# A change to a kernel

A Trainium2 kernel in raw Bass for eight cores. Each change is traced through the code before it is run; then its result is given, and at the end why.

## The inputs

From the reference program:

~~~python
kernel_name = 'mk_seq_postln_d1_jaxref_1024_29d540'
~~~

The reference program's inputs, by name, type and shape, before any split over the cores:

~~~text
L0_attn_x: float32 [1, 16384, 1024]
L0_attn_qkv_w: float32 [1024, 3072]
L0_attn_qkv_b: float32 [3072]
L0_attn_rq_w: float32 [1024, 256]
L0_attn_rq_b: float32 [256]
L0_attn_rkv_w: float32 [1024, 512]
L0_attn_rkv_b: float32 [512]
L0_attn_rout_w: float32 [256, 1024]
L0_attn_rout_b: float32 [1024]
L0_attn_out_w: float32 [1024, 1024]
L0_attn_out_b: float32 [1024]
L0_attn_gl_w: float32 [64, 1]
L0_attn_gr_w: float32 [64, 1]
L0_ffn_router_w: float32 [16, 1024]
L0_ffn_correction_bias: float32 [16]
L0_ffn_gate_w: float32 [16, 1024, 256]
L0_ffn_up_w: float32 [16, 1024, 256]
L0_ffn_down_w: float32 [16, 256, 1024]
L0_ffn_shared_gate_w: float32 [2048, 1024]
L0_ffn_shared_up_w: float32 [2048, 1024]
L0_ffn_shared_down_w: float32 [1024, 2048]
~~~

## The kernel

This version passes the check below. Parts that the changes do not touch are left out, as marked.

~~~python
import numpy as np
import concourse.bass as bass
import concourse.mybir as mybir
from concourse.alu_op_type import AluOpType as OP
from concourse.bass_utils import run_bass_kernel_spmd
from contextlib import ExitStack
F32 = mybir.dt.float32
BF16 = mybir.dt.bfloat16
I32 = mybir.dt.int32
U32 = mybir.dt.uint32
AF = mybir.ActivationFunctionType
AXX = mybir.AxisListType.X
NEGF = -1e9
NT = 79
def R3(a):
    return a.rearrange("(n p) m -> p n m", p=128)
INPUTS = [("x_all", [16384, 1024]), ("x_own", [2048, 1024]),
          ("x_halo", [128, 1024]), ("qkv_w", [1024, 3072]),
          ("rq_w", [1024, 256]), ("rkv_w", [1024, 512]),
          ("rout_w", [256, 1024]), ("out_w", [1024, 1024]),
          ("router_wT", [1024, 16]), ("wx_in", [128, 16, 6144]),
          ("gu_in", [128, 16, 2048]), ("sdw_in", [128, 16384]), ("ident_in", [128, 128]),
# ... lines 23 to 30 left out
SCRATCH = [("local_sp", [128, 8, 2048], BF16), ("y1_sp", [16, 128, 1024], F32),
           ("hs_sp", [16, 128, 16, 128], BF16),
           ("xs_sp", [NT * 128, 1024], BF16), ("ys_sp", [NT * 128, 1024], F32)]
CONSTS_SP = [("routbt", [128, 8]), ("latflag", [128, 16])]
CONSTS_GE = [("rep16", [16, 8, 128]), ("glgr", [128, 16, 16]), ("latmask", [128, 16, 64])]
# ... lines 36 to 40 left out
def declare(nc, ctx):
# ... lines 42 to 44 left out
    for nm, shp in INPUTS:
        k.d[nm] = nc.dram_tensor(nm, shp, F32, kind="ExternalInput").ap()
    for nm, shp, dt in SCRATCH:
        k.d[nm] = nc.dram_tensor(nm, shp, dt, kind="Internal").ap()
    k.d["out"] = nc.dram_tensor("out", [2048, 1024], F32, kind="ExternalOutput").ap()
    k.t = {}
    for nm, shp, dt in [("ident", [128, 128], BF16), ("corr", [128, 16], F32), ("epsv", [128, 1], F32),
                        ("routerw", [128, 8, 16], BF16), ("slotu", [128, 4, 16], U32),
                        ("wk", [128, 4, 16], F32)]:
        k.t[nm] = ctx.enter_context(nc.sbuf_tensor(nm, shp, dt))
    k.cc = ExitStack()
    for nm, shp in CONSTS_SP:
        k.t[nm] = k.cc.enter_context(nc.sbuf_tensor(nm, shp, F32))
    for nm, shp in CONSTS_GE:
        k.t[nm] = k.cc.enter_context(nc.sbuf_tensor(nm, shp, BF16))
    for nm, shp, dt in [("rq_sb", [128, 2, 2048], BF16), ("rk_bd", [128, 2, 2, 64], BF16),
                        ("rv_bd", [128, 2, 2, 64], BF16)]:
        k.t[nm] = k.cc.enter_context(nc.sbuf_tensor(nm, shp, dt))
    k.cp = ExitStack()
    for nm, shp in CONSTS_SP0:
        k.t[nm] = k.cp.enter_context(nc.sbuf_tensor(nm, shp, F32))
    for nm, shp in CONSTS_GE0:
        k.t[nm] = k.cp.enter_context(nc.sbuf_tensor(nm, shp, BF16))
    for nm, shp, dt in [("qb8", [128, 8], F32), ("rqb8", [128, 2], F32), ("pooledfm", [128, 8, 64], BF16)]:
        k.t[nm] = k.cp.enter_context(nc.sbuf_tensor(nm, shp, dt))
    k.sem = lambda nm: ctx.enter_context(nc.semaphore(nm))
    k.s_cst, k.s_gec, k.s_eps = k.sem("cst"), k.sem("gec"), k.sem("eps")
    k.s_rkvw, k.s_routw = k.sem("rkvw_ld"), k.sem("routw_ld")
    k.s_outw, k.s_routerw = k.sem("outw_ld"), k.sem("routerw_ld")
    k.s_locsp = k.sem("locsp")
    k.s_gu = [k.sem(f"gu_ld{i}") for i in range(4)]
    k.s_zfill = k.sem("zfill")
    k.lg_mm = k.sem("lg_mm")
    k.s_y1st = [k.sem(f"y1st{i}") for i in range(2)]
    return k
CST_ALL = 16 * (len(CONSTS_SP) + len(CONSTS_SP0) + 1)
GEC_ALL = 16 * (len(CONSTS_GE) + len(CONSTS_GE0) + 1)
ZFILL_ALL = 16 * 10
Y1ST_ALL = 16 * 8
KB = 1024
W0 = 229344 - 192 * KB
Y1BF_OFF = W0 + 48 * KB
GU_OFF = W0 + 80 * KB
Y1FM_OFF = W0 + 144 * KB
HST_OFF = W0 + 176 * KB
GU_GROUPS = [(0, 4), (4, 8), (8, 12), (12, 16)]
RN = 4
def proj_units(c):
    return (["q"] * 8 + (["kh"] * 8 + ["vh"] * 2 if c == 0 else []) + ["k"] * 8 + ["v"] * 8
            + ["rq"] * 2)
def pr_table():
    out, na, nd = [], 0, 0
    for c in range(4):
        for kind in proj_units(c):
            a, v = kind in ("q", "kh", "k", "rq"), kind in ("kh", "k", "vh", "v")
            na, nd = na + a, nd + v
            out.append((na if a else 0, nd if v else 0))
    for kind in ("a", "a", "a", "d", "d"):
        na, nd = na + (kind == "a"), nd + (kind == "d")
        out.append((na if kind == "a" else 0, nd if kind == "d" else 0))
    return out
def pr_base(c):
    return 0 if c == 0 else 36 + 26 * (c - 1)
def phase0(k):
    nc, d, t = k.nc, k.d, k.t
    c0 = ExitStack()
    S = lambda n, s, dt: c0.enter_context(nc.sbuf_tensor(n, s, dt))
    PS = lambda n, s, dt: c0.enter_context(nc.psum_tensor(n, s, dt))
# ... lines 113 to 147 left out
    PR = pr_table()
    act_to = lambda n: max(a for a, _ in PR[:n + 1])
    dve_to = lambda n: max(v for _, v in PR[:n + 1])
    ITER = 32 + 4
    def units_of(slot, i):
        if slot > 3:
            return []
        kinds = proj_units(slot)
        n = len(kinds)
        if slot == 0:
            return list(enumerate(kinds)) if i == 0 else []
        lo, hi = n * i // 32, n * (i + 1) // 32
        return [(j, kinds[j]) for j in range(lo, hi)] if i < 32 else []
    def gpsimd_p0(e):
        e.dma_start(out=xown[:], in_=R3(d["x_own"][0:512, :])).then_inc(s_xown, 16)
# ... lines 163 to 165 left out
        for nm_, _ in CONSTS_GE + CONSTS_GE0 + [("ident", 0)]:
# ... lines 167 to 171 left out
        for c in range(4):
# ... lines 173 to 178 left out
            if c == 3:
                e.wait_ge(s_xfm[1], 128)
                e.dma_start(out=rkvw, in_=R3(d["rkv_w"])).then_inc(k.s_rkvw, 16)
                e.dma_start(out=t["routerw"][:], in_=R3(d["router_wT"])).then_inc(k.s_routerw, 16)
            for j in range(0 if c == 0 else 16 * c + RN, min(64, 16 * c + 16 + RN)):
                if j >= RN:
                    e.wait_ge(pool_mm, j - RN + 1)
# ... lines 186 to 188 left out
        for nm_, _ in CONSTS_SP + CONSTS_SP0 + [("corr", 0)]:
            e.dma_start(out=t[nm_][:], in_=d[nm_ + "_in"]).then_inc(k.s_cst, 16)
        def turn(c):
            e.wait_ge(s_xown, 16 * (c + 1))
            if c >= 2:
                e.wait_ge(pr_mm, pr_base(c - 1))
            for tt in range(4):
                e.dma_start_transpose(out=xfm[c % 2][:, :, tt * 128:(tt + 1) * 128], in_=xown[:, tt, :]
                                      ).then_inc(s_xfm[c % 2], 16)
        def store(c):
            e.wait_ge(pv_ev, 32 * (c + 1))
            e.dma_start(out=d["local_sp"][:, :, c * 512:(c + 1) * 512], in_=local_sb[:]
                        ).then_inc(k.s_locsp, 16)
# ... lines 202 to 211 left out
    def tensor_p0(e):
        def free_pr(n):
            if n >= 2:
                a, v = PR[n - 2]
                if a:
                    e.wait_ge(pr_act, a)
                if v:
                    e.wait_ge(pr_dve, v)
        def pool_pair(j):
            e.wait_ge(s_ring[j % RN], 16 * (j // RN + 1))
            m0 = (j // 2) % 32
            for h in range(2):
                for b in range(2):
                    o = 64 * h + 32 * b
                    m = e.matmul(ps_pool[o:o + 32, :], zpool[:, 32 - m0:64 - m0],
                                 ring[:, j % RN, h, b * 512:(b + 1) * 512], start=(j == 0), stop=(j == 63))
            m.then_inc(pool_mm, 1)
        def mm8(n, out, lhs, rhs):
            free_pr(n)
            for kk in range(8):
                i = e.matmul(out, lhs(kk), rhs(kk), start=(kk == 0), stop=(kk == 7))
            i.then_inc(pr_mm, 1)
# ... lines 234 to 263 left out
        def scores(c, g):
            G = 32 * c + g
# ... lines 266 to 279 left out
        def turns(c, g):
            G = 32 * c + g
            if G >= 2:
                e.wait_ge(pT_ev, G - 1)
            e.wait_ge(nm, G + 1)
            for j in range(4):
                m = e.transpose(ps_bt[G % 2][:, j * 128:(j + 1) * 128],
                                pn_b[:, G % 3, j * 128:(j + 1) * 128], ident[:])
            m.then_inc(bt_mm, 1)
        def values(c, g):
            G = 32 * c + g
# ... lines 291 to 341 left out
    def scalar_p0(e):
# ... lines 343 to 372 left out
        def exps(c, g):
            G = 32 * c + g
            e.wait_ge(mx, G + 1)
            for hh in range(2):
                a = e.activation(out=p_b[:, G % 2, hh * 256:(hh + 1) * 256],
                                 in_=ps_sc[G % 2][:, hh * 256:(hh + 1) * 256], func=AF.Exp,
                                 bias=mn_sb[:, G % 4, hh:hh + 1], accum_out=ssum[:, G % 4, hh:hh + 1])
            a.then_inc(ex, 1)
        def take_values(c, g):
            G = 32 * c + g
            qt, f = divmod(g, 8)
            e.wait_ge(pv_mm, G + 1)
            if g == 0 and c >= 1:
                e.wait_ge(k.s_locsp, 16 * c)
            e.copy(out=local_sb[:, f, qt * 128:qt * 128 + 128], in_=ps_pv[:, 0:128]).then_inc(pv_ev, 1)
# ... lines 388 to 414 left out
    def vector_p0(e):
# ... lines 416 to 447 left out
        def tails(c):
            n = pr_base(c) - 1
            e.wait_ge(pr_act, act_to(n))
            e.wait_ge(pr_dve, dve_to(n))
            if c >= 2:
                e.wait_ge(sc_mm, 32 * (c - 2) + 8)
                e.wait_ge(pv_mm, 32 * (c - 2) + 8)
            e.tensor_copy(out=k_bd[c % 2][:, :, :, 0:128].rearrange("p a b x -> p (a b) x"),
                          in_=k_bd[(c - 1) % 2][:, :, :, 512:640].rearrange("p a b x -> p (a b) x"))
            e.tensor_copy(out=v_sb[c % 2][:, 0, :], in_=v_sb[(c - 1) % 2][:, 4, :]).then_inc(tail_cp, 1)
        def maxima(c, g):
            G = 32 * c + g
            e.wait_ge(sc_mm, G + 1)
            e.tensor_reduce(out=mn_sb[:, G % 4, :], in_=ps_sc[G % 2][:].rearrange("p (s x) -> p s x", s=2),
                            axis=AXX, op=OP.max, negate=True).then_inc(mx, 1)
        def norms(c, g):
            G = 32 * c + g
# ... lines 465 to 479 left out
        def take_turns(c, g):
            G = 32 * c + g
            e.wait_ge(bt_mm, G + 1)
            if G >= 2:
                e.wait_ge(pv_mm, G - 1)
            e.tensor_copy(out=pT_b[:, G % 2, :], in_=ps_bt[G % 2][:]).then_inc(pT_ev, 1)
# ... lines 486 to 522 left out
def gen_table():
    out, na, nd = [], 0, 0
    for c in range(4):
        for kind in ["d"] * 2 + ["a"] * 2 + ["a"] * 8 + ["a"] + ["d"] * 8:
            na, nd = na + (kind == "a"), nd + (kind == "d")
            out.append((na if kind == "a" else 0, nd if kind == "d" else 0))
    return out
GEN_CHUNK = 21
def phase1(k):
    nc, d, t = k.nc, k.d, k.t
    AT = lambda n, s, dt, off: nc.alloc_sbuf_tensor_at(n, s, dt, offset=off)
# ... lines 534 to 536 left out
    k.ps_lg = k.ctx.enter_context(nc.psum_tensor("ps_lg", [128, 512], F32))
    c1 = ExitStack()
    S = lambda n, s, dt: c1.enter_context(nc.sbuf_tensor(n, s, dt))
    PS = lambda n, s, dt: c1.enter_context(nc.psum_tensor(n, s, dt))
    outw = AT("outw", [128, 8, 1024], BF16, W0)
    localre = AT("localre", [128, 2, 8, 512], BF16, W0 + 16 * KB)
    remote = AT("remote", [128, 8, 512], BF16, W0 + 32 * KB)
    mixed = AT("mixed", [128, 8, 512], BF16, W0 + 40 * KB)
    xres = AT("xres", [128, 2, 1024], F32, HST_OFF)
    y0b = AT("y0b", [128, 2, 1024], F32, HST_OFF + 8 * KB)
    C = GU_OFF + 32 * KB
# ... lines 548 to 554 left out
    d_bf = AT("d_bf", [128, 2, 512], BF16, C + 28 * KB)
    zero = AT("zero", [128, 1024], BF16, C + 30 * KB)
    latout = S("latout", [128, 2, 512], BF16)
    lmax = S("lmax", [128, 2, 8], F32)
# ... lines 559 to 562 left out
    negm, lnv, rstd, nmr = (S(n, [128, 16], F32) for n in ("negm1", "lnv1", "rstd1", "nmr1"))
    assert nc.sbuf_base <= W0
    gen = [PS(f"gen{i}", [128, 512], F32) for i in range(3)]
    tr = [PS(f"tr1{i}", [128, 1024], BF16) for i in range(2)]
# ... lines 567 to 575 left out
    y1b_ok, y1f_ok, mix = k.sem("y1b_ok"), k.sem("y1f_ok"), k.sem("mix")
    z_ok = k.sem("z_ok")
    GEN = gen_table()
    act_of = lambda n: max(a for a, _ in GEN[:n + 1])
# ... lines 580 to 584 left out
    TR_ORDER = []
# ... lines 586 to 594 left out
    def gpsimd_p1(e):
        e.dma_start(out=routw[:], in_=R3(d["rout_w"])).then_inc(k.s_routw, 16)
        e.dma_start(out=outw[:], in_=R3(d["out_w"])).then_inc(k.s_outw, 16)
        for i, (j0, j1) in enumerate(GU_GROUPS[:2]):
            e.dma_start(out=k.gu[:, j0:j1].rearrange("p j a b x -> p j (a b x)"),
                        in_=d["gu_in"][:, j0:j1]).then_inc(k.s_gu[i], 16)
        e.wait_ge(s_outb, 16)
        for T in range(16):
            e.wait_ge(s_xres[T % 2], 16 * (T // 2 + 1))
            e.tensor_tensor(out=xres[:, T % 2, :], in0=xres[:, T % 2, :], in1=outbrep[:], op=OP.add
                            ).then_inc(xo, 1)
    def sync_p1(e):
        def load_local(c):
            if c >= 2:
                e.wait_ge(mix, 8 * (c - 1))
            e.dma_start(out=localre[:, c % 2], in_=d["local_sp"][:, :, c * 512:(c + 1) * 512]
                        ).then_inc(s_lre[c % 2], 16)
        def load_x(T):
            e.dma_start(out=xres[:, T % 2, :], in_=d["x_own"][T * 128:(T + 1) * 128, :]
                        ).then_inc(s_xres[T % 2], 16)
        load_local(0)
        e.dma_start(out=outbrep[:], in_=d["outbrep_in"]).then_inc(s_outb, 16)
        load_x(0)
        load_x(1)
        load_local(1)
        for T in range(16):
            if T in (2, 6):
                load_local(T // 4 + 2)
            if T + 2 < 16:
                e.wait_ge(y0, T + 1)
                load_x(T + 2)
            e.wait_ge(y1f_ok, T + 1)
            e.dma_start(out=d["y1_sp"][T], in_=y1f[:, T % 2, :]).then_inc(k.s_y1st[T % 2], 16)
        for s in k.s_y1st:
            e.wait_ge(s, Y1ST_ALL)
    def tensor_p1(e):
        def free_gen(n):
            if n >= 3:
                a, v = GEN[n - 3]
                if a:
                    e.wait_ge(gen_act, a)
                if v:
                    e.wait_ge(gen_dve, v)
        def free_tr(m):
            if m >= 2:
                e.wait_ge(tr_ev, m - 1)
        def lat_scores(c, p):
            n = g_sc(c, p)
            free_gen(n)
            o = gen[n % 3]
            mask = t["latmask"][:, 4 * c + 2 * p:4 * c + 2 * p + 2, :].unsqueeze(2).broadcast_to([128, 2, 4, 64])
            e.matmul(o[:], t["ident"][:], mask, start=True, stop=False)
            for q in range(2):
# ... lines 648 to 654 left out
        def lat_turns(c):
            m_ = tr_lat(c)
            free_tr(m_)
            for p in range(2):
                e.wait_ge(lnm, 2 * c + p + 1)
                for q in range(2):
                    for fh in range(2):
                        o = 512 * fh + 256 * p + 128 * q
                        m = e.transpose(tr[m_ % 2][:, o:o + 128],
                                        lpn[:, p, 4 * q + 2 * fh:4 * q + 2 * fh + 2, :].rearrange(
                                            "p a b -> p (a b)"), t["ident"][:])
            m.then_inc(tr_mm, 1)
        def lat_values(c):
            e.wait_ge(tr_ev, tr_lat(c) + 1)
            for fh in range(2):
                n = g_pv(c, fh)
                free_gen(n)
                e.matmul(gen[n % 3][:], t["rv_bd"][:, fh].rearrange("p a b -> p (a b)"), lpT[:, fh, :],
                         start=True, stop=True).then_inc(pv_mm, 1)
        def remotes(c, lo, hi):
            if lo == 0:
                e.wait_ge(gen_act, GEN[g_pv(c, 1)][0])
                if c == 0:
                    e.wait_ge(k.s_routw, 16)
            for of in range(lo, hi):
                n = g_ro(c, of)
                free_gen(n)
                for lc in range(2):
                    m = e.matmul(gen[n % 3][:], routw[:, lc, of * 128:(of + 1) * 128], latout[:, lc, :],
                                 start=(lc == 0), stop=(lc == 1))
                m.then_inc(ro_mm, 1)
        def gates(c):
            n = g_gz(c)
            e.wait_ge(gen_act, GEN[g_ro(c, 7)][0])
            e.wait_ge(s_lre[c % 2], 16 * (c // 2 + 1))
            free_gen(n)
            for f in range(8):
                e.matmul(gen[n % 3][0:16, :], t["glgr"][:, f, :], localre[:, c % 2, f, :],
                         start=(f == 0), stop=False)
            for f in range(8):
                m = e.matmul(gen[n % 3][0:16, :], t["glgr"][:, 8 + f, :], remote[:, f, :],
                             start=False, stop=(f == 7))
            m.then_inc(gz_mm, 1)
        def reps(c):
            e.wait_ge(gen_act, GEN[g_gz(c)][0])
            for f in range(8):
                n = g_rep(c, f)
                free_gen(n)
                e.matmul(gen[n % 3][:], t["rep16"][:, f, :], tf_sb[:], start=True, stop=True
                         ).then_inc(rep_mm, 1)
        def outs(T):
# ... lines 706 to 710 left out
            if T >= 1:
                e.wait_ge(y0, T)
            for nh in range(2):
                for cc in range(8):
                    m = e.matmul(ps_out[:, nh * 512:(nh + 1) * 512], mixed[:, cc, mt * 128:(mt + 1) * 128],
                                 outw[:, cc, nh * 512:(nh + 1) * 512], start=(cc == 0), stop=(cc == 7))
            m.then_inc(out_mm, 1)
        def turns(T):
            m_ = tr_y1(T)
            free_tr(m_)
            e.wait_ge(y1b_ok, T + 1)
            for c in range(8):
                m = e.transpose(tr[m_ % 2][:, c * 128:(c + 1) * 128], k.y1bf[:, T, c * 128:(c + 1) * 128],
                                t["ident"][:])
            m.then_inc(tr_mm, 1)
        def logits(T):
            e.wait_ge(tr_ev, tr_y1(T) + 1)
            if T == 0:
                e.wait_ge(k.s_routerw, 16)
            for c in range(8):
                m = e.matmul(k.ps_lg[:, T * 16:(T + 1) * 16], k.y1fm[:, c, T * 128:(T + 1) * 128],
                             t["routerw"][:, c, :], start=(c == 0), stop=(c == 7))
            m.then_inc(k.lg_mm, 1)
        for s in range(6):
            A, B = s < 4, 1 <= s < 5
# ... lines 736 to 770 left out
    def scalar_p1(e):
        def exps(c, p):
            e.wait_ge(gen_dve, GEN[g_sc(c, p)][1])
            e.activation(out=lsc[:, p], in_=lsc[:, p], func=AF.Exp).then_inc(lex, 1)
        def take_lat(c):
            m_ = tr_lat(c)
            e.wait_ge(tr_mm, m_ + 1)
            e.copy(out=lpT[:].rearrange("p a b -> p (a b)"), in_=tr[m_ % 2][:]).then_inc(tr_ev, 1)
            for fh in range(2):
                n = g_pv(c, fh)
                e.wait_ge(pv_mm, 2 * c + fh + 1)
                e.copy(out=latout[:, fh, :], in_=gen[n % 3][:]).then_inc(gen_act, 1)
        def remotes(c, lo, hi):
            for of in range(lo, hi):
                n = g_ro(c, of)
                e.wait_ge(ro_mm, 8 * c + of + 1)
                if of == 0 and c >= 1:
                    e.wait_ge(mix, 8 * c)
                e.activation(out=remote[:, of, :], in_=gen[n % 3][:], func=AF.Identity,
                             bias=t["routbt"][:, of:of + 1]).then_inc(gen_act, 1)
        def tanhs(c):
            e.wait_ge(gz_mm, c + 1)
            if c >= 1:
                e.wait_ge(rep_mm, 8 * c)
            e.activation(out=tf_sb[:], in_=gen[g_gz(c) % 3][0:16, :], func=AF.Tanh, scale=0.5
                         ).then_inc(gen_act, 1)
# ... lines 797 to 806 left out
                e.wait_ge(k.s_y1st[T % 2], 16 * (T // 2))
            e.activation(out=y1f[:, T % 2, :], in_=y0b[:, T % 2, :], func=AF.Identity,
                         scale=rstd[:, T:T + 1], bias=nmr[:, T:T + 1]).then_inc(y1f_ok, 1)
        def take(T):
            m_ = tr_y1(T)
            e.wait_ge(tr_mm, m_ + 1)
            e.copy(out=k.y1fm[:, :, T * 128:(T + 1) * 128], in_=tr[m_ % 2][:].rearrange(
                "p (n m) -> p n m", n=8)).then_inc(tr_ev, 1)
        e.wait_ge(k.s_eps, 1)
        e.wait_ge(z_ok, 1)
        for r in range(0, NT * 128, 1024):
            n = min(8, NT - r // 128)
            e.dma_start(out=d["xs_sp"][r:r + 128 * n].rearrange("(p n) m -> p n m", p=128),
                        in_=zero[:].unsqueeze(1).broadcast_to([128, n, 1024])).then_inc(k.s_zfill, 16)
        for s in range(6):
            A, B = s < 4, 1 <= s < 5
            c, T0 = s, 4 * (s - 1)
            if A:
                exps(c, 0)
                exps(c, 1)
            if s >= 2:
                norm(T0 - 1)
                take(T0 - 1)
# ... lines 830 to 845 left out
    def vector_p1(e):
        def lat_sub(c, p):
            L = 2 * c + p
            n = g_sc(c, p)
            ps = gen[n % 3][:].rearrange("p (a b) -> p a b", b=64)
            e.wait_ge(sc_mm, L + 1)
            e.tensor_reduce(out=lmax[:, p, :], in_=ps, axis=AXX, op=OP.max)
            e.drain()
            e.tensor_tensor(out=lsc[:, p], in0=ps, in1=lmax[:, p, :].unsqueeze(2).broadcast_to([128, 8, 64]),
                            op=OP.subtract).then_inc(gen_dve, 1)
        def lat_norm(c, p):
            L = 2 * c + p
# ... lines 858 to 870 left out
            e.tensor_tensor(out=lpn[:, p], in0=lsc[:, p],
                            in1=lsum[:, p, :].unsqueeze(2).broadcast_to([128, 8, 64]), op=OP.mult
                            ).then_inc(lnm, 1)
        def mixes(c):
# ... lines 875 to 908 left out
        def norm(T):
            e.wait_ge(ln, T + 1)
            e.tensor_scalar(out=k.y1bf[:, T, :], in0=y0b[:, T % 2, :], scalar1=rstd[:, T:T + 1],
                            scalar2=nmr[:, T:T + 1], op0=OP.mult, op1=OP.add).then_inc(y1b_ok, 1)
        e.memset(zero[:], 0.0).then_inc(z_ok, 1)
        for s in range(6):
            A, B = s < 4, 1 <= s < 5
# ... lines 916 to 939 left out
        blk.sync(sync_p1)
        blk.gpsimd(gpsimd_p1)
    c1.close()
    k.cc.close()
def ffn(k):
    nc, d, t = k.nc, k.d, k.t
    cf = ExitStack()
    AT = lambda n, s, dt, off: nc.alloc_sbuf_tensor_at(n, s, dt, offset=off)
    gu, y1bf, y1fm = k.gu, k.y1bf, k.y1fm
    wx = AT("wx", [128, 16, 6144], BF16, W0)
    hst = AT("hst", [128, 2, 16, 2, 128], BF16, HST_OFF)
    sdw = AT("sdw", [128, 16, 1024], BF16, W0)
    hsr = AT("hsr", [128, 4, 16, 128], BF16, W0 + 36 * KB)
    y1r = AT("y1r", [128, 4, 1024], F32, W0 + 52 * KB)
    cg = [AT(f"cg{i}", [128, 4, 1024], F32, W0 + 72 * KB + 16 * KB * i) for i in range(3)]
    L = 9472
    assert nc.sbuf_base <= L
    teo = AT("teo", [128, NT], I32, L)
    rstd, nmr, negm, lnv = (AT(n, [128, 16], F32, L + 320 + 64 * i)
                            for i, n in enumerate(("rstd", "nmr", "negm", "lnv")))
    bnst = AT("bnst", [128, 2, 12], F32, L + 576)
    mv = AT("mv", [128, 16, 2], F32, L + 672)
    L += 832
    yb = AT("yb", [128, 2, 1024], F32, L)
    xr = [AT(f"xr{i}", [128, 1024], BF16, L + 8192 + 2048 * i) for i in range(3)]
    xT = AT("xT", [128, 2, 8, 128], BF16, L + 14336)
    sg2 = AT("sg2", [128, 2, 256], BF16, L + 18432)
    h2 = AT("h2", [128, 2, 256], BF16, L + 19456)
    hT = AT("hT", [128, 2, 2, 128], BF16, L + 20480)
    assert L + 21504 <= W0
    sgs = AT("sgs", [128, 2, 512], BF16, L)
    rc = AT("rc", [128, 368], F32, L + 2048)
    tef = AT("tef", [128, NT], F32, L + 3520)
    endt = AT("endt", [128, 16], F32, L + 3840)
    lo = AT("lo", [128, 256], BF16, L + 3904)
    L += 4416
    sco, scor, sb, maskd = (AT(n, [128, 16, 16], F32, L + 1024 * i)
                            for i, n in enumerate(("sco", "scor", "sb", "maskd")))
    tmp = sco
    oh = AT("oh", [128, 4, 16, 16], F32, L + 4096)
# ... lines 980 to 982 left out
    gsum, cge, cgt, grank, gmask = (AT(n, [128, 16, 4], F32, L + 10752 + 256 * i)
                                    for i, n in enumerate(("gsum", "cge", "cgt", "grank", "gmask")))
    vals = AT("vals", [128, 16, 8], F32, L + 12032)
    idx = AT("idx", [128, 16, 8], U32, L + 12544)
    keepb = AT("keepb", [128, 16, 16], BF16, L + 13056)
    slotf = AT("slotf", [128, 4, 16], F32, L + 13568)
    tm, ne, ntl, st = (AT(n, [128, 16], F32, L + 13824 + 64 * i)
                       for i, n in enumerate(("tm", "ne", "ntl", "st")))
    ps = [cf.enter_context(nc.psum_tensor(f"ps{i}", [128, 512], F32)) for i in range(4)]
    tr = [cf.enter_context(nc.psum_tensor(f"tr{i}", [128, 1024], BF16)) for i in range(3)]
    psd = [[ps[0], ps[1]], [ps[2], ps[3]]]
    s_rc, s_lo, s_sdw = k.sem("rc_ld"), k.sem("lo_ld"), k.sem("sdw_ld")
    s_hst = [k.sem(f"hs_st{i}") for i in range(2)]
    s_scat = k.sem("scat")
    s_wx = [k.sem(f"wx_ld{i}") for i in range(16)]
    s_xr = [k.sem(f"xr{i}") for i in range(3)]
    s_ys = [k.sem(f"ys{i}") for i in range(2)]
    s_hsr = [k.sem(f"hsr{i}") for i in range(4)]
    s_y1r = [k.sem(f"y1r{i}") for i in range(4)]
    s_cg = [k.sem(f"cg{i}") for i in range(3)]
    s_o = [k.sem(f"out_st{i}") for i in range(4)]
    sco_ok, keep_ok, pos_mm, slot_ok, te_ok = (k.sem(n) for n in ("sco_ok", "keep_ok", "pos_mm", "slot_ok",
                                                                  "te_ok"))
    sg_mm, su_mm, ssilu, sh = (k.sem(n) for n in ("sg_mm", "su_mm", "ssilu", "sh"))
    xt_mm, gu_mm, ht_mm, dn_mm = (k.sem(n) for n in ("xt_mm", "gu_mm", "ht_mm", "dn_mm"))
    xt_ev, rsilu, hm, ht_ev = (k.sem(n) for n in ("xt_ev", "rsilu", "hm", "ht_ev"))
    yea, yed = k.sem("yea"), k.sem("yed")
    sd_mm, y2a, cgf, agg2, od = (k.sem(n) for n in ("sd_mm", "y2a", "cgf", "agg2", "od"))
    def gpsimd_f(e):
        e.dma_start(out=lo[:], in_=d["lo_in"]).then_inc(s_lo, 16)
        e.wait_ge(k.s_zfill, ZFILL_ALL)
        for i in (2, 3):
            j0, j1 = GU_GROUPS[i]
            e.dma_start(out=gu[:, j0:j1].rearrange("p j a b x -> p j (a b x)"),
                        in_=d["gu_in"][:, j0:j1]).then_inc(k.s_gu[i], 16)
        def load_expert(x):
            e.dma_start(out=wx[:, x], in_=d["wx_in"][:, x]).then_inc(s_wx[x], 16)
        for x in range(4):
            load_expert(x)
        e.wait_ge(slot_ok, 1)
        for T in range(16):
            for kk in range(4):
                e.indirect_dma_start(out=d["xs_sp"], in_=y1bf[:, T, :],
                                     out_offset=bass.IndirectOffsetOnAxis(
                                         ap=t["slotu"][:, kk, T:T + 1], axis=0),
                                     in_offset=None).then_inc(s_scat, 16)
        e.wait_ge(s_scat, 16 * 64)
        load_expert(4)
        load_expert(5)
        for x in range(6, 12):
            e.wait_ge(su_mm, 4 * (3 * (x - 6) + 1))
            load_expert(x)
        for s in s_hst:
            e.wait_ge(s, 16 * 4)
        for x in range(12, 16):
            load_expert(x)
        e.wait_ge(dn_mm, 66)
        for g in range(4):
            e.dma_start(out=sdw[:, 4 * g:4 * g + 4].rearrange("p a b -> p (a b)"),
                        in_=d["sdw_in"][:, 4096 * g:4096 * g + 4096]).then_inc(s_sdw, 16)
        e.wait_ge(dn_mm, NT)
        e.wait_ge(s_ys[0], 16 * 40)
        e.wait_ge(s_ys[1], 16 * 39)
        for T in range(16):
            if T >= 3:
                e.wait_ge(cgf, T - 2)
            for kk in range(4):
                e.indirect_dma_start(out=cg[T % 3][:, kk, :], out_offset=None, in_=d["ys_sp"],
                                     in_offset=bass.IndirectOffsetOnAxis(
                                         ap=t["slotu"][:, kk, T:T + 1], axis=0)
                                     ).then_inc(s_cg[T % 3], 16)
    def sync_f(e):
# ... lines 1055 to 1061 left out
        def load_x(i):
            if i >= 3:
                e.wait_ge(xt_mm, i - 2)
            e.dma_start(out=xr[i % 3][:], in_=d["xs_sp"][i * 128:(i + 1) * 128, :]
                        ).then_inc(s_xr[i % 3], 16)
        def store_y(i):
            e.wait_ge(yea, i + 1)
            e.wait_ge(yed, i + 1)
            e.dma_start(out=d["ys_sp"][i * 128:(i + 1) * 128, :], in_=yb[:, i % 2, :]
                        ).then_inc(s_ys[i % 2], 16)
        def load_hidden(T):
            e.dma_start(out=hsr[:, T % 4], in_=d["hs_sp"][T]).then_inc(s_hsr[T % 4], 16)
        def load_y1(T):
            e.dma_start(out=y1r[:, T % 4, :], in_=d["y1_sp"][T]).then_inc(s_y1r[T % 4], 16)
        e.wait_ge(s_scat, 16 * 64)
        e.wait_ge(te_ok, 1)
        for i in range(3):
            load_x(i)
        for i in range(NT):
            if i + 3 < NT:
                load_x(i + 3)
            if i >= 3:
                store_y(i - 3)
            if i == 74:
                e.wait_ge(dn_mm, 69)
                for T in range(4):
                    load_hidden(T)
                    load_y1(T)
        for i in range(NT - 3, NT):
            store_y(i)
        for T in range(16):
# ... lines 1093 to 1103 left out
    def tensor_f(e):
        def places():
            e.wait_ge(s_lo, 16)
            e.wait_ge(keep_ok, 1)
            kb = keepb[:].rearrange("p a b -> p (a b)")
            e.matmul(k.ps_lg[:, 0:256], lo[:, 128:256], kb, start=True, stop=True)
            e.matmul(k.ps_lg[:, 256:512], lo[:, 0:128], kb, start=True, stop=False)
            for s in range(1, 16):
                m = e.matmul(k.ps_lg[:, 256 + 16 * s:512], lo[:, 128:256], kb[:, 0:256 - 16 * s],
                             start=False, stop=(s == 15))
            m.then_inc(pos_mm, 1)
        def gate_up(n):
            j, b = divmod(n, 4)
            if n >= 2:
                e.wait_ge(ssilu, n - 1)
            for c in range(8):
                m = e.matmul(ps[n % 2][:], gu[:, j, 0, c, :], y1fm[:, c, b * 512:(b + 1) * 512],
                             start=(c == 0), stop=(c == 7))
            m.then_inc(sg_mm, 1)
            if n >= 2:
                e.wait_ge(sh, n - 1)
            for c in range(8):
                m = e.matmul(ps[2 + n % 2][:], gu[:, j, 1, c, :], y1fm[:, c, b * 512:(b + 1) * 512],
                             start=(c == 0), stop=(c == 7))
            m.then_inc(su_mm, 1)
        firsts = {4 * j0: g for g, (j0, _) in enumerate(GU_GROUPS)}
        for n in range(64):
            if n in firsts:
                e.wait_ge(k.s_gu[firsts[n]], 16)
            if n == 13:
                places()
            gate_up(n)
        flat = wx[:].rearrange("p a b -> p (a b)")
        def expert_base(name, i):
            reg = e.alloc_register(f"{name}{i}")
            e.reg_load(reg, teo[0:1, i:i + 1])
            off = e.snap(reg, min_val=0, max_val=15 * 6144)
            e.free_register(reg)
            return off
        def expert_matmul(out, x, off, at, start, stop):
            o = off + at
            m = e.matmul(out, x, flat[:, bass.DynSlice(o, 512)], start=start, stop=stop)
            if at > 0:
                e.free_register(e.lower_val(o))
            e.free_register(e.lower_val(o * 2))
            e.free_register(e.lower_val(o * 2 + W0))
            return m
        def x_transposes(i):
            e.wait_ge(s_xr[i % 3], 16 * (i // 3 + 1))
            if i >= 2:
                e.wait_ge(xt_ev, i - 1)
            for c in range(8):
                m = e.transpose(tr[i % 2][:, c * 128:(c + 1) * 128], xr[i % 3][:, c * 128:(c + 1) * 128],
                                t["ident"][:])
            m.then_inc(xt_mm, 1)
        def expert_gate_up(i):
            off = expert_base("gate_up_expert", i)
            if i < 16:
                e.wait_ge(s_wx[i], 16)
            if i == 0:
                e.wait_ge(ssilu, 64)
                e.wait_ge(sh, 64)
            if i >= 2:
                e.wait_ge(hm, i - 1)
            e.wait_ge(xt_ev, i + 1)
            for c in range(8):
                m = expert_matmul(ps[i % 2][:], xT[:, i % 2, c, :], off, 512 * c, c == 0, c == 7)
            m.then_inc(gu_mm, 1)
            e.free_register(off.val)
        def h_transposes(i):
            e.wait_ge(hm, i + 1)
            if i >= 1:
                e.wait_ge(ht_ev, i)
            for c in range(2):
                m = e.transpose(tr[2][:, c * 128:(c + 1) * 128], h2[:, i % 2, c * 128:(c + 1) * 128],
                                t["ident"][:])
            m.then_inc(ht_mm, 1)
        def expert_down(i):
            off = expert_base("down_expert", i)
            if i >= 1:
                e.wait_ge(yea, i)
                e.wait_ge(yed, i)
            e.wait_ge(ht_ev, i + 1)
            for nh in range(2):
                for c in range(2):
                    m = expert_matmul(ps[2 + nh][:], hT[:, i % 2, c, :], off, 4096 + c * 1024 + nh * 512,
                                      c == 0, c == 1)
            m.then_inc(dn_mm, 1)
            e.free_register(off.val)
        e.wait_ge(te_ok, 1)
        x_transposes(0)
        for i in range(NT + 2):
            if i + 1 < NT:
                x_transposes(i + 1)
            if i < NT:
                expert_gate_up(i)
            if 1 <= i <= NT:
                h_transposes(i - 1)
            if i >= 2:
                expert_down(i - 2)
        e.wait_ge(s_sdw, 64)
        e.wait_ge(hm, NT)
        e.wait_ge(yea, NT)
        e.wait_ge(yed, NT)
        for T in range(16):
            e.wait_ge(s_hsr[T % 4], 16 * (T // 4 + 1))
            if T >= 2:
                e.wait_ge(y2a, T - 1)
            for nh in range(2):
                for c in range(16):
                    m = e.matmul(psd[T % 2][nh][:], hsr[:, T % 4, c, :], sdw[:, c, nh * 512:(nh + 1) * 512],
                                 start=(c == 0), stop=(c == 15))
            m.then_inc(sd_mm, 1)
    def scalar_f(e):
# ... lines 1218 to 1220 left out
        for n in range(64):
            e.wait_ge(sg_mm, n + 1)
            if n >= 2:
                e.wait_ge(sh, n - 1)
            e.activation(out=sgs[:, n % 2, :], in_=ps[n % 2][:], func=AF.Silu).then_inc(ssilu, 1)
        def take_x(i):
            e.wait_ge(xt_mm, i + 1)
            if i >= 2:
                e.wait_ge(gu_mm, i - 1)
            e.copy(out=xT[:, i % 2].rearrange("p n m -> p (n m)"), in_=tr[i % 2][:]).then_inc(xt_ev, 1)
        def expert_silu(i):
            e.wait_ge(gu_mm, i + 1)
            if i >= 2:
                e.wait_ge(hm, i - 1)
            e.activation(out=sg2[:, i % 2, :], in_=ps[i % 2][:, 0:256], func=AF.Silu).then_inc(rsilu, 1)
        take_x(0)
        for i in range(NT + 2):
            if i + 1 < NT:
                take_x(i + 1)
            if i < NT:
                expert_silu(i)
            if i >= 2:
                j = i - 2
                e.wait_ge(dn_mm, j + 1)
                if j >= 2:
                    e.wait_ge(s_ys[j % 2], 16 * (j // 2))
                e.copy(out=yb[:, j % 2, 0:512], in_=ps[2][:]).then_inc(yea, 1)
        for T in range(16):
            e.wait_ge(agg2, T + 1)
# ... lines 1250 to 1259 left out
    def vector_f(e):
        def hidden(n):
            j, b = divmod(n, 4)
            e.wait_ge(ssilu, n + 1)
            e.wait_ge(su_mm, n + 1)
            if n % 8 == 0 and n >= 16:
                e.wait_ge(s_hst[(n // 8) % 2], 16 * (n // 16))
            e.tensor_tensor(out=hst[:, (j // 2) % 2, 4 * b:4 * b + 4, j % 2, :],
                            in0=sgs[:, n % 2, :].rearrange("p (a b) -> p a b", a=4),
                            in1=ps[2 + n % 2][:].rearrange("p (a b) -> p a b", a=4),
                            op=OP.mult).then_inc(sh, 1)
        def spread(a, axis):
            return a.unsqueeze(axis).broadcast_to([128, 16, 16])
        def scores():
            e.wait_ge(sco_ok, 1)
# ... lines 1275 to 1278 left out
            sb4 = sb[:].rearrange("p t (g e) -> p t g e", e=4)
            for pi, (i, j) in enumerate([(0, 1), (0, 2), (0, 3), (1, 2), (1, 3), (2, 3)]):
                e.tensor_tensor(out=prs[:, :, pi, :], in0=sb4[:, :, :, i], in1=sb4[:, :, :, j], op=OP.add)
            e.drain()
# ... lines 1283 to 1287 left out
        def groups():
            for gi in range(4):
                gs = gsum[:, :, gi:gi + 1].broadcast_to([128, 16, 4])
                e.tensor_tensor(out=cge[:], in0=gsum[:], in1=gs, op=OP.is_ge)
                e.tensor_tensor(out=cgt[:], in0=gsum[:], in1=gs, op=OP.is_gt)
# ... lines 1293 to 1296 left out
                elif gi == 3:
                    e.tensor_reduce(out=gr, in_=cge[:, :, 0:3], axis=AXX, op=OP.add)
                else:
                    e.tensor_reduce(out=gr, in_=cge[:, :, 0:gi], axis=AXX, op=OP.add)
                    e.tensor_reduce(out=tm[:], in_=cgt[:, :, gi + 1:4], axis=AXX, op=OP.add)
# ... lines 1302 to 1375 left out
        def slots():
            for kk in range(4):
                e.tensor_tensor(out=tmp[:], in0=oh[:, kk], in1=slot[:], op=OP.mult)
                e.drain()
                e.tensor_reduce(out=slotf[:, kk, :], in_=tmp[:], axis=AXX, op=OP.add)
                e.drain()
            e.tensor_copy(out=t["slotu"][:], in_=slotf[:]).then_inc(slot_ok, 1)
# ... lines 1383 to 1395 left out
        ROUTE = {1: scores, 3: groups, 5: masked, 7: chosen, 10: weights, 14: starts, 15: slots,
# ... lines 1397 to 1401 left out
        for i in range(NT + 2):
# ... lines 1403 to 1415 left out
            if i >= 2:
                j = i - 2
                e.wait_ge(dn_mm, j + 1)
                if j >= 2:
                    e.wait_ge(s_ys[j % 2], 16 * (j // 2))
                e.tensor_copy(out=yb[:, j % 2, 512:1024], in_=ps[3][:]).then_inc(yed, 1)
        for T in range(16):
            y = y1r[:, T % 4, :]
# ... lines 1424 to 1451 left out
def build():
    nc = bass.Bass("TRN2", target_bir_lowering=False, dynamic_dma_scratch_size=8192)
    with ExitStack() as ctx:
        k = declare(nc, ctx)
        phase0(k)
        phase1(k)
        ffn(k)
    return nc
def _host_consts():
    NEG = np.float32(NEGF)
# ... lines 1462 to 1485 left out
def make_in_maps(inputs):
# ... lines 1487 to 1500 left out
    wx = np.ascontiguousarray(np.concatenate(
        [np.concatenate([gate, up], 3).transpose(2, 0, 1, 3).reshape(128, 16, 4096),
         dn.transpose(2, 0, 1, 3).reshape(128, 16, 2048)], 2))
# ... lines 1504 to 1508 left out
    base = {
# ... lines 1510 to 1531 left out
        "rvb_in": np.ascontiguousarray(
            np.tile(f32c(inputs["L0_attn_rkv_b"])[256:][None, :], (128, 1))),
        "routbt_in": np.ascontiguousarray(
            f32c(inputs["L0_attn_rout_b"]).reshape(8, 128).T),
        "outbrep_in": np.ascontiguousarray(
            np.tile(f32c(inputs["L0_attn_out_b"])[None, :], (128, 1))),
        "vbrep_in": np.ascontiguousarray(np.tile(qkv_b[2048:][None, :], (128, 1))),
        "corr_in": np.ascontiguousarray(
            np.tile(f32c(inputs["L0_ffn_correction_bias"])[None, :], (128, 1))),
    }
    NEG = np.float32(NEGF)
# ... lines 1543 to 1566 left out
def kernel(**inputs):
    in_maps = make_in_maps(inputs)
    nc = build()
    res = run_bass_kernel_spmd(nc, in_maps, core_ids=list(range(8)))
    out = np.concatenate([r["out"] for r in res.results], axis=0)
    return out.reshape(1, 16384, 1024).astype(np.float32)
~~~

## The check

Each version is built for the chip and then run in the instruction-level simulator with its race detector on. The run must end, and the outputs must be finite and agree with the reference within bounds. A version can fail by a data race, a semaphore race, a deadlock, NaN or inf, wrong values, a read of memory that it has not written, or a refusal by the build. The simulator fills memory that was never written with NaN and refuses most reads of bytes that still belong to an earlier tile.

## Change 1, to the kernel above

~~~diff
--- before.py
+++ after.py
@@ -79,7 +79,7 @@
     return k
 CST_ALL = 16 * (len(CONSTS_SP) + len(CONSTS_SP0) + 1)
 GEC_ALL = 16 * (len(CONSTS_GE) + len(CONSTS_GE0) + 1)
-ZFILL_ALL = 16 * 10
+ZFILL_ALL = 16 * 16
 Y1ST_ALL = 16 * 8
 KB = 1024
 W0 = 229344 - 192 * KB
@@ -617,7 +617,13 @@
         load_x(0)
         load_x(1)
         load_local(1)
+        def fill(T):
+            r, n = 640 * T, min(5, NT - 5 * T)
+            e.dma_start(out=d["xs_sp"][r:r + 128 * n].rearrange("(p n) m -> p n m", p=128),
+                        in_=zero[:].unsqueeze(1).broadcast_to([128, n, 1024])).then_inc(k.s_zfill, 16)
+        e.wait_ge(z_ok, 1)
         for T in range(16):
+            fill(T)
             if T in (2, 6):
                 load_local(T // 4 + 2)
             if T + 2 < 16:
@@ -813,11 +819,6 @@
             e.copy(out=k.y1fm[:, :, T * 128:(T + 1) * 128], in_=tr[m_ % 2][:].rearrange(
                 "p (n m) -> p n m", n=8)).then_inc(tr_ev, 1)
         e.wait_ge(k.s_eps, 1)
-        e.wait_ge(z_ok, 1)
-        for r in range(0, NT * 128, 1024):
-            n = min(8, NT - r // 128)
-            e.dma_start(out=d["xs_sp"][r:r + 128 * n].rearrange("(p n) m -> p n m", p=128),
-                        in_=zero[:].unsqueeze(1).broadcast_to([128, n, 1024])).then_inc(k.s_zfill, 16)
         for s in range(6):
             A, B = s < 4, 1 <= s < 5
             c, T0 = s, 4 * (s - 1)
@@ -946,7 +947,7 @@
     cf = ExitStack()
     AT = lambda n, s, dt, off: nc.alloc_sbuf_tensor_at(n, s, dt, offset=off)
     gu, y1bf, y1fm = k.gu, k.y1bf, k.y1fm
-    wx = AT("wx", [128, 16, 6144], BF16, W0)
+    wxs = [AT(f"wxs{i}", [128, 15 * 6144 + 512], BF16, W0 + 1024 * i) for i in range(12)]
     hst = AT("hst", [128, 2, 16, 2, 128], BF16, HST_OFF)
     sdw = AT("sdw", [128, 16, 1024], BF16, W0)
     hsr = AT("hsr", [128, 4, 16, 128], BF16, W0 + 36 * KB)
@@ -994,7 +995,9 @@
     s_rc, s_lo, s_sdw = k.sem("rc_ld"), k.sem("lo_ld"), k.sem("sdw_ld")
     s_hst = [k.sem(f"hs_st{i}") for i in range(2)]
     s_scat = k.sem("scat")
-    s_wx = [k.sem(f"wx_ld{i}") for i in range(16)]
+    s_wx = [k.sem(f"wx_ld{i}") for i in range(5)]
+    EXPERTS = [(0, 4), (4, 6), (6, 9), (9, 12), (12, 16)]
+    FIRST = {x0: g for g, (x0, _) in enumerate(EXPERTS)}
     s_xr = [k.sem(f"xr{i}") for i in range(3)]
     s_ys = [k.sem(f"ys{i}") for i in range(2)]
     s_hsr = [k.sem(f"hsr{i}") for i in range(4)]
@@ -1015,10 +1018,17 @@
             j0, j1 = GU_GROUPS[i]
             e.dma_start(out=gu[:, j0:j1].rearrange("p j a b x -> p j (a b x)"),
                         in_=d["gu_in"][:, j0:j1]).then_inc(k.s_gu[i], 16)
-        def load_expert(x):
-            e.dma_start(out=wx[:, x], in_=d["wx_in"][:, x]).then_inc(s_wx[x], 16)
-        for x in range(4):
-            load_expert(x)
+        def load_experts(g):
+            x0, x1 = EXPERTS[g]
+            for c in range(12):
+                src = d["wx_in"][:, :, 512 * c:512 * c + 512]
+                y1 = min(x1, 15)
+                dst = wxs[c][:, 0:15 * 6144].rearrange("p (x m) -> p x m", m=6144)
+                e.dma_start(out=dst[:, x0:y1, 0:512], in_=src[:, x0:y1, :]).then_inc(s_wx[g], 16)
+                if x1 == 16:
+                    e.dma_start(out=wxs[c][:, 15 * 6144:15 * 6144 + 512], in_=src[:, 15, :]
+                                ).then_inc(s_wx[g], 16)
+        load_experts(0)
         e.wait_ge(slot_ok, 1)
         for T in range(16):
             for kk in range(4):
@@ -1027,15 +1037,14 @@
                                          ap=t["slotu"][:, kk, T:T + 1], axis=0),
                                      in_offset=None).then_inc(s_scat, 16)
         e.wait_ge(s_scat, 16 * 64)
-        load_expert(4)
-        load_expert(5)
-        for x in range(6, 12):
-            e.wait_ge(su_mm, 4 * (3 * (x - 6) + 1))
-            load_expert(x)
+        load_experts(1)
+        e.wait_ge(su_mm, 28)
+        load_experts(2)
+        e.wait_ge(su_mm, 64)
+        load_experts(3)
         for s in s_hst:
             e.wait_ge(s, 16 * 4)
-        for x in range(12, 16):
-            load_expert(x)
+        load_experts(4)
         e.wait_ge(dn_mm, 66)
         for g in range(4):
             e.dma_start(out=sdw[:, 4 * g:4 * g + 4].rearrange("p a b -> p (a b)"),
@@ -1133,20 +1142,16 @@
             if n == 13:
                 places()
             gate_up(n)
-        flat = wx[:].rearrange("p a b -> p (a b)")
-        def expert_base(name, i):
-            reg = e.alloc_register(f"{name}{i}")
+        base = {}
+        def load_base(i):
+            reg = e.alloc_register(f"tile_expert{i}")
             e.reg_load(reg, teo[0:1, i:i + 1])
-            off = e.snap(reg, min_val=0, max_val=15 * 6144)
+            base[i] = e.snap(reg, min_val=0, max_val=15 * 6144)
             e.free_register(reg)
-            return off
-        def expert_matmul(out, x, off, at, start, stop):
-            o = off + at
-            m = e.matmul(out, x, flat[:, bass.DynSlice(o, 512)], start=start, stop=stop)
-            if at > 0:
-                e.free_register(e.lower_val(o))
-            e.free_register(e.lower_val(o * 2))
-            e.free_register(e.lower_val(o * 2 + W0))
+        def expert_matmul(out, x, i, at, start, stop):
+            off = base[i]
+            m = e.matmul(out, x, wxs[at // 512][:, bass.DynSlice(off, 512)], start=start, stop=stop)
+            e.free_register(e.lower_val(off * 2 + (W0 + 2 * at)))
             return m
         def x_transposes(i):
             e.wait_ge(s_xr[i % 3], 16 * (i // 3 + 1))
@@ -1157,9 +1162,8 @@
                                 t["ident"][:])
             m.then_inc(xt_mm, 1)
         def expert_gate_up(i):
-            off = expert_base("gate_up_expert", i)
-            if i < 16:
-                e.wait_ge(s_wx[i], 16)
+            if i in FIRST:
+                e.wait_ge(s_wx[FIRST[i]], 16 * 24 if i == 12 else 16 * 12)
             if i == 0:
                 e.wait_ge(ssilu, 64)
                 e.wait_ge(sh, 64)
@@ -1167,9 +1171,8 @@
                 e.wait_ge(hm, i - 1)
             e.wait_ge(xt_ev, i + 1)
             for c in range(8):
-                m = expert_matmul(ps[i % 2][:], xT[:, i % 2, c, :], off, 512 * c, c == 0, c == 7)
+                m = expert_matmul(ps[i % 2][:], xT[:, i % 2, c, :], i, 512 * c, c == 0, c == 7)
             m.then_inc(gu_mm, 1)
-            e.free_register(off.val)
         def h_transposes(i):
             e.wait_ge(hm, i + 1)
             if i >= 1:
@@ -1179,21 +1182,23 @@
                                 t["ident"][:])
             m.then_inc(ht_mm, 1)
         def expert_down(i):
-            off = expert_base("down_expert", i)
             if i >= 1:
                 e.wait_ge(yea, i)
                 e.wait_ge(yed, i)
             e.wait_ge(ht_ev, i + 1)
             for nh in range(2):
                 for c in range(2):
-                    m = expert_matmul(ps[2 + nh][:], hT[:, i % 2, c, :], off, 4096 + c * 1024 + nh * 512,
+                    m = expert_matmul(ps[2 + nh][:], hT[:, i % 2, c, :], i, 4096 + c * 1024 + nh * 512,
                                       c == 0, c == 1)
             m.then_inc(dn_mm, 1)
-            e.free_register(off.val)
+            e.free_register(e.lower_val(base[i] * 2))
+            e.free_register(base[i].val)
         e.wait_ge(te_ok, 1)
+        load_base(0)
         x_transposes(0)
         for i in range(NT + 2):
             if i + 1 < NT:
+                load_base(i + 1)
                 x_transposes(i + 1)
             if i < NT:
                 expert_gate_up(i)
~~~

### Trace

1. The hunks in order.
 - `ZFILL_ALL` goes from 160 to 256.
 - `sync_p1` gains `fill(T)` in its 16 trips and a wait on `z_ok`. It touches `xs_sp`, `zero` and `s_zfill`.
 - `scalar_p1` loses the `z_ok` wait and the ten fills.
 - `wx` becomes twelve overlapping `wxs{i}`, each 15*6144+512 BF16, at W0 + 1024*i.
 - `s_wx` shrinks to five semaphores, with the tables `EXPERTS` and `FIRST`.
 - `load_expert` becomes `load_experts(g)`: 12 DMAs per group, 24 for the last, with new `su_mm` waits.
 - `tensor_f` loads one base register per tile in `load_base` and shares it between gate/up and down. The wait becomes `if i in FIRST`.

2. Do the fills cover `xs_sp` exactly once? `r, n = 640 * T, min(5, NT - 5 * T)`. T=0 gives rows 0 to 639. T=7 gives 4480 to 5119. T=15 gives r=9600, n=min(5,4)=4, rows 9600 to 10111, and 79*128=10112. There is no gap and no overlap. The view `(p n) m` and the broadcast source `[128, n, 1024]` have equal shapes, and both sides are BF16, so the sync queue performs no cast. Sixteen DMAs times 16 is 256, equal to `ZFILL_ALL`.

3. Is `zero` written before the reads, and does it stay intact? `e.memset(zero[:], 0.0).then_inc(z_ok, 1)` comes first among the printed calls at the end of `vector_p1`, and sync waits `e.wait_ge(z_ok, 1)` ahead of its loop. `zero` lies at W0+142 KB to W0+144 KB. Groups 0 and 1 of `gu` end at W0+112 KB, `d_bf` ends at W0+142 KB, and `y1fm` starts at W0+144 KB. The next printed writer of those bytes is `gu` group 3, which comes after `e.wait_ge(k.s_zfill, ZFILL_ALL)`. The DMA page of the Trainium skill says only the full count means all data has landed, and the wait is for the sum of all sixteen. The reads of `zero` and writes of `xs_sp` are therefore complete there.

4. Are the fills ordered with the scatter and the later loads? The scatter is issued by `gpsimd_f` after that same wait. `load_x` in `sync_f` waits `s_scat` at 16*64, so the fill, scatter and load are chained. This holds even though the last fills are issued late in phase 1.

5. Can the fill block sync, or does scalar lose an ordering it needed? `fill` contains no wait, so it adds no edge beyond `z_ok`, and that memset depends on nothing printed from sync. The scalar `z_ok` wait guarded only the removed DMAs among the printed lines. Part of `scalar_p1` is left out; nothing printed there uses `zero`. No cycle appears.

6. Do the twelve `wxs` fit? Each is 92672 elements, 185344 bytes. The last starts at W0+11264 and ends at W0+196608. W0 is 229344-196608=32736, so the end is 229344, the same byte where `wx` ended. Nothing grows.

7. Do the loads write the same bytes that the matmuls read? For expert x and column block c, `dst[:, x0:y1, 0:512]` addresses W0 + 1024c + 12288x. That is `wx[:, x, 512c:512c+512]`. The view uses only 0:92160, giving 15 experts, so expert 15 needs its own DMA at 92160 to 92672; group 4 issues it for each c. On the read side `at // 512` is 0 to 7 for gate/up. For down, 4096 + c*1024 + nh*512 gives 8, 9, 10, 11. `DynSlice(off, 512)` with off at most 92160 ends at 92672, exactly the tensor's size. Source shapes `[128, 4, 512]`, `[128, 2, 512]`, `[128, 3, 512]` and `[128, 512]` match. The fp32 to BF16 cast is issued on GpSimd, where the DMA page permits it.

8. Are the grouped loads early for bytes still in use? Group 0 fills W0 to W0+48 KB and `y1bf` starts at 48 KB, so they touch but do not overlap. Group 1 covers 48 to 72 KB, inside `y1bf`, issued after `s_scat` at 1024. Group 2 covers 73728 to 110592 relative to W0. That is the tail of `y1bf` plus `gu` from 81920 for 28672 bytes; at 4096 bytes per j this is j=0 to 6. The gate is `e.wait_ge(su_mm, 28)`, and 28 = 7*4, so j=0 to 6 is finished. The old waits were 4, 16 and 28 for experts 6, 7 and 8, so this one dominates them. Group 3 covers 110592 to 147456, j=7 to 15, behind 64. Group 4 starts at 147456 = 144 KB, over `y1fm` and `hst`; 64 covers the `y1fm` reads and the retained `s_hst` waits cover the stores. All these close.

9. Can those waits hang against the tensor queue? The 64 `gate_up` calls run before any expert tile and need `s_gu`, `s_lo`, `ssilu`, `sh` and `keep_ok`, but no `s_wx`. `su_mm` therefore reaches 64 without groups 2 to 4.

10. Does each tile wait for its expert? `FIRST` is {0:0, 4:1, 6:2, 9:3, 12:4}. Tile 0 waits 192 = 12*16; tile 12 waits 384 = 24*16. Both are full totals, so no partial arrival meets them. The old rule guaranteed experts 0 to i before tile i. Tile 5 now has groups 0 and 1, experts 0 to 5. Tile 7 has experts 0 to 8. Tile 15 has all of them. Every guarantee is at least the former one. `tile_experts`, which sets `teo`, is partly left out, but it is unchanged.

11. Are the base registers sound? `load_base(0)` follows `e.wait_ge(te_ok, 1)`, and base i+1 is loaded in trip i. Tile 0 reads base[0]; in trip 2 `expert_down(0)` uses and frees it. The last, base[78], is loaded in trip 77 and freed in trip 80. Live at once are bases i-2 to i+1, three doubled values and a temporary, about eight or nine. Each expression `off * 2 + (W0 + 2 * at)` matches the tensor's start, because W0 + 1024*(at//512) equals W0 + 2*at; it is freed after each matmul. The doubled value and the base are freed once per tile. The values come from `snap`, so they do not go stale. The Trainium skill does not say the register count, but the live set is bounded and does not grow over 79 tiles.

12. Does the late reuse of the region change? `sdw` still loads after `dn_mm` 66, and `hsr` and `y1r` after 69. The tensor order of `expert_gate_up`, `h_transposes` and `expert_down` is the same, and the matmuls read the same bytes as step 7 showed. The PSUM start and stop flags, banks and their waits are untouched.

13. Weighing: no fault was found. The riskiest new access is group 2's early write over `gu` j=0 to 6, closed by `e.wait_ge(su_mm, 28)`. Next is the read of expert 15 at the very end of each `wxs`, closed by the separate DMA and the wait for 384. The remaining doubt is the builder's handling of shared register expressions. The forecast is a pass.

Verdict before the run: it passes the check (chance of passing: 84 in 100).

### Result

The version passed the check.

## Why change 1 passed

A near version read memory that it had not written, or went out of bounds:

~~~text
RuntimeError: Attempt to read data for sbuf tensor wxs0_7909 (id: 81) accessed memory that's potentially conflicting with
  - wx_7908 (line 948, 
~~~

From that version to this one:

~~~diff
--- before.py
+++ after.py
@@ -948,5 +948,4 @@
     AT = lambda n, s, dt, off: nc.alloc_sbuf_tensor_at(n, s, dt, offset=off)
     gu, y1bf, y1fm = k.gu, k.y1bf, k.y1fm
-    wx = AT("wx", [128, 16, 6144], BF16, W0)
     wxs = [AT(f"wxs{i}", [128, 15 * 6144 + 512], BF16, W0 + 1024 * i) for i in range(12)]
     hst = AT("hst", [128, 2, 16, 2, 128], BF16, HST_OFF)
@@ -997,5 +996,7 @@
     s_hst = [k.sem(f"hs_st{i}") for i in range(2)]
     s_scat = k.sem("scat")
-    s_wx = [k.sem(f"wx_ld{i}") for i in range(16)]
+    s_wx = [k.sem(f"wx_ld{i}") for i in range(5)]
+    EXPERTS = [(0, 4), (4, 6), (6, 9), (9, 12), (12, 16)]
+    FIRST = {x0: g for g, (x0, _) in enumerate(EXPERTS)}
     s_xr = [k.sem(f"xr{i}") for i in range(3)]
     s_ys = [k.sem(f"ys{i}") for i in range(2)]
@@ -1018,8 +1019,15 @@
             e.dma_start(out=gu[:, j0:j1].rearrange("p j a b x -> p j (a b x)"),
                         in_=d["gu_in"][:, j0:j1]).then_inc(k.s_gu[i], 16)
-        def load_expert(x):
-            e.dma_start(out=wx[:, x], in_=d["wx_in"][:, x]).then_inc(s_wx[x], 16)
-        for x in range(4):
-            load_expert(x)
+        def load_experts(g):
+            x0, x1 = EXPERTS[g]
+            for c in range(12):
+                src = d["wx_in"][:, :, 512 * c:512 * c + 512]
+                y1 = min(x1, 15)
+                dst = wxs[c][:, 0:15 * 6144].rearrange("p (x m) -> p x m", m=6144)
+                e.dma_start(out=dst[:, x0:y1, 0:512], in_=src[:, x0:y1, :]).then_inc(s_wx[g], 16)
+                if x1 == 16:
+                    e.dma_start(out=wxs[c][:, 15 * 6144:15 * 6144 + 512], in_=src[:, 15, :]
+                                ).then_inc(s_wx[g], 16)
+        load_experts(0)
         e.wait_ge(slot_ok, 1)
         for T in range(16):
@@ -1030,13 +1038,12 @@
                                      in_offset=None).then_inc(s_scat, 16)
         e.wait_ge(s_scat, 16 * 64)
-        load_expert(4)
-        load_expert(5)
-        for x in range(6, 12):
-            e.wait_ge(su_mm, 4 * (3 * (x - 6) + 1))
-            load_expert(x)
+        load_experts(1)
+        e.wait_ge(su_mm, 28)
+        load_experts(2)
+        e.wait_ge(su_mm, 64)
+        load_experts(3)
         for s in s_hst:
             e.wait_ge(s, 16 * 4)
-        for x in range(12, 16):
-            load_expert(x)
+        load_experts(4)
         e.wait_ge(dn_mm, 66)
         for g in range(4):
@@ -1156,6 +1163,6 @@
             m.then_inc(xt_mm, 1)
         def expert_gate_up(i):
-            if i < 16:
-                e.wait_ge(s_wx[i], 16)
+            if i in FIRST:
+                e.wait_ge(s_wx[FIRST[i]], 16 * 24 if i == 12 else 16 * 12)
             if i == 0:
                 e.wait_ge(ssilu, 64)
~~~

The riskiest point is the name under which the weights are written. The simulator tracks which tensor wrote bytes and refuses most reads of them under another name. That rule comes from the message and the check's statement, not from a skill page.

In the near version `wx = AT("wx", ...)` stood beside the twelve `wxs`. Its loads used `out=wx[:, x]`, while `expert_matmul` read `wxs[at // 512]`. The addresses agreed, but the run stopped with a read of `wxs0_7909` "potentially conflicting with" `wx_7908`. The message names that pair.

Here `wx` is gone and `load_experts` writes `dst`, a view of `wxs[c]`. Block c of expert x starts at W0 + 1024c + 12288x. The matmul reads 512 columns at `base[i]` of `wxs[at // 512]`, so writer and reader share one name for each block. The view `wxs[c][:, 0:15 * 6144]` leaves out expert 15, which the separate DMA to `15 * 6144:15 * 6144 + 512` writes under the same name. The twelve tensors' ranges overlap, yet the printed loads write only each tensor's own 512-column blocks, and its matmuls read only those.

The near version's effect on a chip is not run; the addresses there were equal.

The trace in hindsight. Step 7 decided it: it paired `dst` from `wxs[c]` with the read at `at // 512` and found expert 15's own DMA. It compared bytes and never stated that the name matters. Step 13 ranked group 2's early write as the riskiest access, whereas the near run broke on the name. No step's reasoning about the change is false, but step 10 calls `tile_experts` partly left out, and no printed line shows that name: the lines that set `teo` are left out whole. Steps 5 and 10 leaned partly on left-out lines, of `scalar_p1` and of whatever sets `teo`. Step 11 left the register count open; the result settles that the build accepts it, along with step 13's doubt about shared register expressions.

To carry over. When one buffer is replaced by several overlapping tensors at fixed offsets, check that every load writes under the very tensor name that the later reads use, since this simulator refuses most reads of bytes last written under another name, even at equal addresses.
